# A change to a kernel

A Trainium2 kernel in Tile for eight cores. Each change is traced through the code before it is run; then its result is given, and at the end why.

## The inputs

From the reference program:

~~~python
kernel_name = 'mk_xattn_ffn_d1_seqx_r4_47affe'
~~~

The reference program's inputs, by name, type and shape, before any split over the cores:

~~~text
x: bfloat16 [16, 128, 512]
ctx_2048: bfloat16 [16, 128, 512]
L0_xattn_w: bfloat16 [512]
L0_xattn_u: bfloat16 [512]
L0_ffn_gate_w: bfloat16 [512, 16]
L0_ffn_gate_b: bfloat16 [16]
L0_ffn_ew1: bfloat16 [16, 512, 128]
L0_ffn_eb1: bfloat16 [16, 128]
L0_ffn_ew2: bfloat16 [16, 128, 512]
L0_ffn_eb2: bfloat16 [16, 512]
L0_ffn_sw1: bfloat16 [2, 512, 2048]
L0_ffn_sb1: bfloat16 [2, 2048]
L0_ffn_sw2: bfloat16 [2, 2048, 512]
L0_ffn_sb2: bfloat16 [2, 512]
~~~

## The kernel

This version passes the check below.

~~~python
import concourse.bass as bass
import concourse.tile as tile
from concourse import mybir
from concourse.masks import make_identity
from concourse.libnrt import (
    PhysicalAddress,
    get_dma_mask_from_physical,
    logical_to_physical_core_id,
)
FP = mybir.dt.float32
BF = mybir.dt.bfloat16
U32 = mybir.dt.uint32
ALU = mybir.AluOpType
AF = mybir.ActivationFunctionType
ET = mybir.EngineType
D = 512
E = 16
HS = 2048
T = 128
NB = 2
AHEAD = 2
EPS = 1e-5
def input_shard_spec():
    ax = ("core_a", "core_b", "hbm")
    return {"x": (ax, None, None), "ctx_2048": (ax, None, None)}
def kernel(tc: tile.TileContext, ins: dict, outs: list) -> None:
    nc = tc.nc
    out = outs[0][:]
    ins = {k: v[:] for k, v in ins.items()}
    groups = [list(range(8))]
    with (
        tc.sbuf_pool(name="const", bufs=1) as cp,
        tc.sbuf_pool(name="weights", bufs=1) as wp,
        tc.sbuf_pool(name="act", bufs=1) as ap,
        tc.sbuf_pool(name="hid", bufs=8) as hp,
        tc.psum_pool(name="tp", bufs=3) as tp,
        tc.psum_pool(name="hps", bufs=3) as hps,
        tc.psum_pool(name="accp", bufs=1) as accp,
    ):
        recv0 = cp.tile([128, 8, D], BF, name="recv0")
        recv1 = [cp.tile([128, 8, D // 2], BF, name=f"recv1{i}") for i in range(2)]
        with tc.collective(
            replica_groups=groups, shared_outs=[recv0[:], recv1[0][:], recv1[1][:]], sems=3
        ) as cc:
            body(tc, nc, ins, out, cp, wp, ap, hp, tp, hps, accp, recv0, recv1, cc)
def body(tc, nc, ins, out, cp, wp, ap, hp, tp, hps, accp, recv0, recv1, cc):
    V, A, G, S, P = nc.vector, nc.scalar, nc.gpsimd, nc.sync, nc.tensor
    TM = mybir.AxisListType.X
    def loads():
        t = {}
        t["x"] = [cp.tile([T, D], BF, name=f"x{b}") for b in range(NB)]
        t["c"] = [cp.tile([T, D], BF, name=f"c{b}") for b in range(NB)]
        S.dma_start(out=t["x"][0][:], in_=ins["x"][0])
        wu = cp.tile([128, 2, 4], BF, name="wu")
        A.dma_start(out=wu[:, 0, :], in_=ins["L0_xattn_w"].rearrange("(p c) -> p c", c=4))
        S.dma_start(out=t["x"][1][:], in_=ins["x"][1])
        S.dma_start(out=t["c"][0][:], in_=ins["ctx_2048"][0])
        A.dma_start(out=wu[:, 1, :], in_=ins["L0_xattn_u"].rearrange("(p c) -> p c", c=4))
        S.dma_start(out=t["c"][1][:], in_=ins["ctx_2048"][1])
        t["wu"] = wu
        bias_rows = cp.tile([48, 128], BF, name="bias_rows")
        gw = cp.tile([128, 4, E], BF, name="gw")
        b2 = cp.tile([128, D], BF, name="b2")
        G.memset(b2[:], 0.0)
        gb = cp.tile([1, E], BF, name="gb")
        t.update(bias_rows=bias_rows, gw=gw, b2=b2, gb=gb)
        w1 = [
            wp.tile([128, 4, 4, 128], BF, name=f"w1_{g}") for g in range(12)
        ]
        w2 = [wp.tile([128, 4, D], BF, name=f"w2_{g}") for g in range(12)]
        def load1(g):
            if g < 8:
                s, j = g // 4, g % 4
                S.dma_start(
                    out=w1[g][:].rearrange("p c j h -> p c (j h)"),
                    in_=ins["L0_ffn_sw1"][s, :, j * 512 : (j + 1) * 512].rearrange(
                        "(p c) h -> p c h", c=4
                    ),
                )
            else:
                e = (g - 8) * 4
                S.dma_start(
                    out=w1[g][:].rearrange("p e c h -> p e (c h)"),
                    in_=ins["L0_ffn_ew1"][e : e + 4].rearrange("e (p c) h -> p e (c h)", c=4),
                )
        def load2(g):
            if g < 8:
                s, j = g // 4, g % 4
                S.dma_start(
                    out=w2[g][:],
                    in_=ins["L0_ffn_sw2"][s, j * 512 : (j + 1) * 512, :].rearrange(
                        "(j p) d -> p j d", p=128
                    ),
                )
            else:
                e = (g - 8) * 4
                S.dma_start(
                    out=w2[g][:], in_=ins["L0_ffn_ew2"][e : e + 4].rearrange("e p d -> p e d")
                )
        for g in range(12):
            load1(g)
            if g == 0:
                S.dma_start(
                    out=gw[:], in_=ins["L0_ffn_gate_w"].rearrange("(p c) e -> p c e", c=4)
                )
                S.dma_start(out=gb[:], in_=ins["L0_ffn_gate_b"].unsqueeze(0))
                S.dma_start(out=b2[0:16, :], in_=ins["L0_ffn_eb2"])
                S.dma_start(out=b2[16:18, :], in_=ins["L0_ffn_sb2"])
            if g == 1:
                S.dma_start(
                    out=bias_rows[0:32, :],
                    in_=ins["L0_ffn_sb1"].rearrange("s (j p) -> (s j) p", p=128),
                )
                S.dma_start(out=bias_rows[32:48, :], in_=ins["L0_ffn_eb1"])
            if AHEAD <= g < 8:
                load2(g - AHEAD)
            elif g > 8:
                load2(g - AHEAD - 1)
        for g in range(12 - AHEAD - 1, 12):
            load2(g)
        t["w1"], t["w2"] = w1, w2
        return t
    def consts(t):
        k = {}
        idf = cp.tile([128, 128], FP, name="idf")
        make_identity(nc, idf[:])
        idb = cp.tile([128, 128], BF, name="idb")
        G.tensor_copy(out=idb[:], in_=idf[:])
        nhalf = cp.tile([128, 1], FP, name="nhalf")
        G.memset(nhalf[:], -0.5)
        eps = cp.tile([128, 1], FP, name="eps")
        G.memset(eps[:], EPS)
        nidf = cp.tile([128, 128], FP, name="nidf")
        G.tensor_scalar_mul(out=nidf[:], in0=idf[:], scalar1=-1.0)
        ones = cp.tile([128, T], FP, name="ones")
        V.memset(ones[:], 1.0)
        k.update(ones=ones, idf=idf, idb=idb, nhalf=nhalf, eps=eps, nidf=nidf)
        return k
    def consts1(t, k):
        wuf = cp.tile([128, 2, 4], FP, name="wuf")
        G.tensor_copy(out=wuf[:], in_=t["wu"][:])
        uw = cp.tile([128, 4], FP, name="uw")
        G.tensor_add(out=uw[:], in0=wuf[:, 0, :], in1=wuf[:, 1, :])
        nuw = cp.tile([128, 4], FP, name="nuw")
        G.tensor_scalar_mul(out=nuw[:], in0=uw[:], scalar1=-1.0)
        duw = cp.tile([128, 2, 128], FP, name="duw")
        for c in range(2):
            G.tensor_scalar_mul(out=duw[:, c, :], in0=k["idf"][:], scalar1=uw[:, 2 + c : 3 + c])
        oio = cp.tile([128, 130], FP, name="oio")
        G.memset(oio[:], 1.0)
        G.tensor_copy(out=oio[:, 1:129], in_=k["idf"][:])
        k.update(wuf=wuf, uw=uw, nuw=nuw, duw=duw, oio=oio)
    def consts2(k):
        ebase = cp.tile([128, E], FP, name="ebase")
        G.memset(ebase[:], 2.718281828459045)
        iot = cp.tile([128, E], FP, name="iot")
        G.iota(iot[:], pattern=[[1, E]], base=0, channel_multiplier=0,
               allow_small_or_imprecise_dtypes=True)
        ones1 = cp.tile([1, 128], BF, name="ones1")
        G.memset(ones1[:], 1.0)
        c18 = [cp.tile([128, T], BF, name=f"c18_{b}") for b in range(NB)]
        for b in range(NB):
            G.memset(c18[b][:], 0.0)
            G.memset(c18[b][0:32, :], 1.0)
        k.update(ebase=ebase, iot=iot, ones1=ones1, c18=c18)
    x1p, xT, xlo = [None] * NB, [None] * NB, [None] * NB
    class Wkv:
        def __init__(self, b):
            self.b = b
            n = f"_{b}"
            first = b == 0
            self.ob = ap.tile([128, 4, T + 1], FP, name="ob" + n)
            self.qp = [ap.tile([128, 2, 2 * T + 1], FP, name=f"qp{h}" + n) for h in range(2)]
            G.memset(self.ob[:, :, 0:1], 0.0 if first else -1e38)
            for h in range(2):
                G.memset(self.qp[h][:, :, 0:1], 0.0)
            self.rr = [ap.tile([128, 4, 2, T], FP, name=f"rr{h}" + n) for h in range(2)]
            if first:
                for h in range(2):
                    G.memset(self.rr[h][:, 0::2, :, 0:1], 0.0)
                    G.memset(self.rr[h][:, 1::2, :, 0:1], 1.0)
            self.gm = [
                ap.tile([128, 2, T], FP, name=f"gm{h}" + n) for h in range(1 if first else 2)
            ]
            self.ev = [ap.tile([128, 2, T], FP, name=f"ev{h}" + n) for h in range(2)]
            self.den = [ap.tile([128, 2, T], FP, name=f"den{h}" + n) for h in range(2)]
            self.num = [ap.tile([128, 2, T], FP, name=f"num{h}" + n) for h in range(2)]
            self.vT = ap.tile([128, 4, T], FP, name="vT" + n)
            self.kn = ap.tile([T, 4, 128], FP, name="kn" + n)
            self.mv = [ap.tile([128, 2], FP, name=f"mv{i}" + n) for i in range(2)]
            self.rs = [ap.tile([128, 1], FP, name=f"rs{i}" + n) for i in range(2)]
            self.st = ap.tile([128, 4, 6], FP, name="st" + n)
            self.x1 = cp.tile([T, 4, 128], FP, name="x1" + n)
            self.hi = cp.tile([128, 4, T], BF, name="xhi" + n)
            self.lo = cp.tile([128, 4, T], BF, name="xlo" + n)
            x1p[b], xT[b], xlo[b] = self.x1, self.hi, self.lo
            self.yps = []
        def rstd(self, i, act=False):
            if act:
                rs = self.rs[i][:]
                A.activation(out=rs, in_=self.mv[i][:, 1:2], func=AF.Ln, bias=K["eps"][:])
                A.activation(out=rs, in_=rs, func=AF.Exp, scale=-0.5)
                return
            V.tensor_scalar_add(out=self.mv[i][:, 1:2], in0=self.mv[i][:, 1:2], scalar1=EPS)
            G.tensor_tensor(out=self.rs[i][:], in0=self.mv[i][:, 1:2], in1=K["nhalf"][:], op=ALU.pow)
        def ln_stats(self):
            V.bn_stats(out=self.st[:, 0, :], in_=L["x"][self.b][:])
        def ln_aggr(self):
            V.bn_aggr(out=self.mv[0][:], in_=self.st[:, 0, :])
        def ln_bias(self):
            nm = self.xnm = ap.tile([T, 1], FP, name=f"xnm_{self.b}")
            G.tensor_scalar(
                out=nm[:], in0=self.mv[0][:, 0:1], scalar1=self.rs[0][:], scalar2=-1.0,
                op0=ALU.mult, op1=ALU.mult,
            )
        def ln_norm(self):
            xv = L["x"][self.b][:].rearrange("t (p c) -> t c p", c=4)
            for lo, hi in ((0, 1), (1, 2), (2, 4)):
                V.tensor_scalar(
                    out=self.kn[:, lo:hi], in0=xv[:, lo:hi],
                    scalar1=self.mv[0][:, 0:1], scalar2=self.rs[0][:],
                    op0=ALU.subtract, op1=ALU.mult,
                )
        def ln_norm_act(self, h):
            xv = L["x"][self.b][:].rearrange("t (p c) -> t c p", c=4)
            cs = slice(2 * h, 2 * h + 2)
            A.activation(
                out=self.kn[:, cs], in_=xv[:, cs], func=AF.Identity,
                bias=self.xnm[:], scale=self.rs[0][:],
            )
        def v_trans(self):
            vps = tp.tile([128, 4, T], BF, name="tp")
            cv = L["c"][self.b][:].rearrange("t (p c) -> t c p", c=4)
            for c in range(4):
                P.transpose(vps[:, c, :], cv[:, c, :], K["idb"][:])
            return vps
        def v_copy(self, vps):
            A.copy(out=self.vT[:], in_=vps[:])
        def k_trans(self):
            if self.b:
                kk = accp.tile([128, 4, T], FP, name="accB")
                self.k = [kk[:, c, :] for c in range(4)]
            else:
                k0 = hps.tile([128, T], FP, name="hps")
                k1 = hps.tile([128, T], FP, name="hps")
                k2 = tp.tile([128, 2, T], FP, name="tp")
                self.k = [k0[:], k1[:], k2[:, 0, :], k2[:, 1, :]]
                g0, g2 = self.gm[0], accp.tile([128, 2, T], FP, name="accB")
                self.g2 = g2
                self.g = [g0[:, 0, :], g0[:, 1, :], g2[:, 0, :], g2[:, 1, :]]
                for c in range(4):
                    P.transpose(self.k[c], self.kn[:, c, :], K["idf"][:])
                z = self.z = accp.tile([128, 2, T], FP, name="accA")
                self.g_start(2)
                for c in range(2):
                    P.matmul(
                        z[:, c, :], lhsT=self.kn[:, 2 + c, :], rhs=K["idf"][:],
                        start=(c == 0), stop=False,
                    )
                return
            for c in range(4):
                P.transpose(self.k[c], self.kn[:, c, :], K["idf"][:])
        def oscan(self, c):
            V.tensor_tensor_scan(
                out=self.ob[:, c, 1:], data0=self.k[c],
                data1=K["wuf"][:, 0, c : c + 1].to_broadcast([128, T]), initial=-1e38,
                op0=ALU.max, op1=ALU.add,
            )
        def gamma(self, c):
            V.tensor_sub(
                out=self.gm[c // 2][:, c % 2, :], in0=self.k[c], in1=self.ob[:, c, 0:T]
            )
        def relu_state(self, h):
            rr, gm = self.rr[h], self.gm[h]
            V.tensor_scalar(out=rr[:, 0], in0=gm[:], scalar1=0.0, scalar2=None, op0=ALU.max)
            V.tensor_scalar(out=rr[:, 1], in0=gm[:], scalar1=-1.0, scalar2=0.0, op0=ALU.mult, op1=ALU.max)
        def gamma_pe(self, c):
            P.matmul(
                self.g[c], lhsT=K["nidf"][:], rhs=self.ob[:, c, 0:T], start=False, stop=(c != 2)
            )
        def z_pe(self):
            for c in range(2):
                P.matmul(
                    self.z[:, c, :], lhsT=K["nidf"][:], rhs=self.ob[:, 2 + c, 0:T],
                    start=False, stop=(c == 1),
                )
        def z_uw(self):
            for c in range(2):
                P.matmul(
                    self.z[:, c, :], lhsT=K["duw"][:, c, :], rhs=K["ones"][:], start=False, stop=False
                )
        def exp_z(self):
            r = self.rr[1]
            A.activation(out=r[:, 3, :, 1:T], in_=self.z[:, :, 1:T], func=AF.Relu, scale=-1.0)
            A.activation(out=r[:, 2, :, 1:T], in_=self.z[:, :, 1:T], func=AF.Exp, scale=-1.0)
            A.activation(out=r[:, 3, :, 1:T], in_=r[:, 3, :, 1:T], func=AF.Exp, scale=-1.0)
        def g_start(self, c):
            P.matmul(
                self.g[c], lhsT=self.kn[:, c, :], rhs=K["idf"][:], start=(c != 3), stop=False
            )
        def exps(self, h, i, bias):
            sgn = -1.0 if i % 2 == 0 else 1.0
            for c in range(2):
                cc_ = 2 * h + c
                kw = {"bias": K["nuw" if i % 2 == 0 else "uw"][:, cc_ : cc_ + 1]} if bias else {}
                A.activation(
                    out=self.rr[h][:, i, c, 1:T], in_=self.g[cc_][:, 1:T], func=AF.Exp, scale=sgn, **kw
                )
        def exp_s(self, h):
            src = self.g2 if h else self.gm[0]
            for cs in ((slice(0, 2),) if h else (slice(0, 1), slice(1, 2))):
                for i, sgn in ((0, -1.0), (1, 1.0)):
                    A.activation(
                        out=self.rr[h][:, i, cs, 1:T], in_=src[:, cs, 1:T], func=AF.Exp, scale=sgn
                    )
        def cap(self, h, lo=0, hi=2):
            rr = self.rr[h]
            V.tensor_scalar_min(out=rr[:, lo:hi], in0=rr[:, lo:hi], scalar1=1.0)
        def capped(self, h, i, out, in1, op):
            V.scalar_tensor_tensor(
                out=out, in0=self.f(self.rr[h][:, i]), scalar=1.0, in1=in1, op0=ALU.min, op1=op
            )
        def relu_c(self):
            for c in range(2):
                G.tensor_scalar(
                    out=self.rr[0][:, 3, c, 1:T], in0=self.gm[0][:, c, 1:T],
                    scalar1=K["uw"][:, c : c + 1], scalar2=0.0, op0=ALU.add, op1=ALU.min,
                )
        def exp_c(self):
            r3 = self.rr[0][:, 3]
            A.activation(out=r3[:, :, 1:T], in_=r3[:, :, 1:T], func=AF.Exp)
        def ap0(self, h):
            self.capped(h, 2, self.f(self.ev[h][:]), self.qp[h][:, 1, 0 : 2 * T], ALU.mult)
        def cap_c(self, h, c):
            rr = self.rr[h]
            V.tensor_scalar_min(out=rr[:, 0:2, c], in0=rr[:, 0:2, c], scalar1=1.0)
        def scan_c(self, h, c):
            rr = self.rr[h]
            V.tensor_tensor_scan(
                out=self.qp[h][:, 0, 1 + c * T : 1 + c * T + T], data0=rr[:, 0, c], data1=rr[:, 1, c],
                initial=0.0, op0=ALU.mult, op1=ALU.add,
            )
        def aq_c(self, h, c):
            V.scalar_tensor_tensor(
                out=self.den[h][:, c], in0=self.rr[h][:, 2, c], scalar=1.0,
                in1=self.qp[h][:, 0, c * T : c * T + T], op0=ALU.min, op1=ALU.mult,
            )
        def ap_c(self, h, c):
            V.scalar_tensor_tensor(
                out=self.ev[h][:, c], in0=self.rr[h][:, 2, c], scalar=1.0,
                in1=self.qp[h][:, 1, c * T : c * T + T], op0=ALU.min, op1=ALU.mult,
            )
        def den_pe(self, h):
            d = hps.tile([128, 2 * T], FP, name="hps")
            P.matmul(d[:], lhsT=K["idf"][:], rhs=self.f(self.rr[h][:, 3]), start=True, stop=False)
            P.matmul(d[:], lhsT=K["idf"][:], rhs=self.f(self.den[h][:]), start=False, stop=True)
            r = self.f(self.den[h][:])
            A.activation(out=r, in_=d[:], func=AF.Ln)
            A.activation(out=r, in_=r, func=AF.Exp, scale=-1.0)
        def aq0(self, h):
            self.capped(h, 2, self.f(self.den[h][:]), self.qp[h][:, 0, 0 : 2 * T], ALU.mult)
        def den0(self, h):
            d = self.den[h]
            V.tensor_add(out=d[:], in0=d[:], in1=self.rr[h][:, 3])
        def wv0(self, h):
            G.tensor_mul(out=self.num[h][:], in0=self.rr[h][:, 3], in1=self.vT[:, 2 * h : 2 * h + 2])
        def wvr0(self, h):
            for c in range(2):
                G.tensor_mul(
                    out=self.num[h][:, c], in0=self.num[h][:, c], in1=self.den[h][:, c]
                )
        def ar0(self, h):
            r2 = self.f(self.rr[h][:, 2])
            self.capped(h, 2, r2, self.f(self.den[h][:]), ALU.mult)
        def arp0(self, h, cs):
            qv = self.qp[h][:, 1, 0 : 2 * T].rearrange("p (c t) -> p c t", c=2)
            V.tensor_mul(out=self.ev[h][:, cs], in0=self.rr[h][:, 2, cs], in1=qv[:, cs])
        def exp_state(self, h):
            A.activation(out=self.rr[h][:, 0:2], in_=self.rr[h][:, 0:2], func=AF.Exp, scale=-1.0)
        def relu_bonus(self, h, c):
            rr, gm = self.rr[h], self.gm[h]
            cc_ = 2 * h + c
            V.tensor_scalar(
                out=rr[:, 2, c, :], in0=gm[:, c, :], scalar1=K["uw"][:, cc_ : cc_ + 1],
                scalar2=0.0, op0=ALU.add, op1=ALU.max,
            )
            V.scalar_tensor_tensor(
                out=rr[:, 3, c, :], in0=rr[:, 2, c, :], scalar=K["uw"][:, cc_ : cc_ + 1],
                in1=gm[:, c, :], op0=ALU.subtract, op1=ALU.subtract,
            )
        def relu_pool(self, h):
            for c in range(2):
                cc_ = 2 * h + c
                G.tensor_scalar(
                    out=self.rr[h][:, 2, c, :], in0=self.gm[h][:, c, :],
                    scalar1=K["uw"][:, cc_ : cc_ + 1], scalar2=0.0, op0=ALU.add, op1=ALU.max,
                )
        def relu_act(self, h, which=(2, 3)):
            rr, gm = self.rr[h], self.gm[h]
            for i, sgn, bias in ((2, 1.0, "uw"), (3, -1.0, "nuw")):
                if i not in which:
                    continue
                for c in range(2):
                    cc_ = 2 * h + c
                    A.activation(
                        out=rr[:, i, c, :], in_=gm[:, c, :], func=AF.Relu, scale=sgn,
                        bias=K[bias][:, cc_ : cc_ + 1],
                    )
        def exp_bonus(self, h):
            rr = self.rr[h]
            A.activation(out=rr[:, 2:4], in_=rr[:, 2:4], func=AF.Exp, scale=-1.0)
        def pool_ev(self, h):
            G.tensor_mul(out=self.ev[h][:], in0=self.rr[h][:, 1], in1=self.vT[:, 2 * h : 2 * h + 2])
        def pool_wv(self, h):
            G.tensor_mul(out=self.num[h][:], in0=self.rr[h][:, 3], in1=self.vT[:, 2 * h : 2 * h + 2])
        def f(self, t):
            return t.rearrange("p c t -> p (c t)")
        def scan(self, h, i):
            rr = self.rr[h]
            d1 = rr[:, 1] if i == 0 else self.ev[h][:]
            V.tensor_tensor_scan(
                out=self.qp[h][:, i, 1:], data0=self.f(rr[:, 0]), data1=self.f(d1), initial=0.0,
                op0=ALU.mult, op1=ALU.add,
            )
        def aq(self, h):
            V.tensor_mul(
                out=self.f(self.den[h][:]), in0=self.f(self.rr[h][:, 2]), in1=self.qp[h][:, 0, 0 : 2 * T]
            )
        def den_(self, h, eng):
            rr = self.rr[h]
            d = self.den[h]
            eng.tensor_add(out=d[:], in0=d[:], in1=rr[:, 3])
        def recip(self, h, act):
            d = self.den[h]
            if act:
                A.activation(out=d[:], in_=d[:], func=AF.Ln)
                A.activation(out=d[:], in_=d[:], func=AF.Exp, scale=-1.0)
            else:
                V.reciprocal(out=d[:], in_=d[:])
        def ap(self, h):
            V.tensor_mul(
                out=self.f(self.ev[h][:]), in0=self.f(self.rr[h][:, 2]), in1=self.qp[h][:, 1, 0 : 2 * T]
            )
        def num_(self, h):
            self.ap(h)
            self.wvadd(h)
        def wvadd(self, h, cs=slice(0, 2), eng=V):
            eng.tensor_add(out=self.num[h][:, cs], in0=self.num[h][:, cs], in1=self.ev[h][:, cs])
        def y_pool(self, h):
            G.tensor_mul(out=self.num[h][:], in0=self.num[h][:], in1=self.den[h][:])
        def y_(self, h, cs=(0, 1)):
            for c in cs:
                V.tensor_mul(out=self.num[h][:, c], in0=self.num[h][:, c], in1=self.den[h][:, c])
        def x_add(self, h):
            y = tp.tile([T, 258], FP, name="tp")
            if not h:
                self.yt2 = []
            self.yt2.append(y)
            self.yps.append(y[:].rearrange("t (c p) -> t c p", c=2)[:, :, 0:128])
            xv = L["x"][self.b][:].rearrange("t (p c) -> t c p", c=4)
            P.matmul(y[:], lhsT=wz[:, 0:128], rhs=wz[:], start=True, stop=False)
            P.matmul(self.yps[h], lhsT=K["idb"][:], rhs=xv[:, 2 * h : 2 * h + 2], start=False, stop=False)
        def y_add(self, h, c, src, stop):
            oc, ic = (128, 0) if c else (0, 1)
            P.matmul(
                self.yt2[h][:, oc : oc + 129], lhsT=src[h][:, c, :], rhs=K["oio"][:, ic : ic + 129],
                start=False, stop=stop,
            )
        def stats2(self, h):
            for c in range(2):
                V.bn_stats(out=self.st[:, 2 * h + c, :], in_=self.yps[h][:, c, :])
        def y_x1(self, h, parts=(0, 1)):
            if 0 in parts:
                self.yt = tp.tile([T, 2, 128], FP, name="tp")
                for c in range(2):
                    P.transpose(self.yt[:, c, :], self.num[h][:, c, :], K["idf"][:])
            if 1 not in parts:
                return
            y = self.yt
            cs = slice(2 * h, 2 * h + 2)
            V.tensor_add(
                out=self.x1[:, cs], in0=y[:], in1=L["x"][self.b][:].rearrange("t (p c) -> t c p", c=4)[:, cs]
            )
            V.bn_stats(out=self.st[:, h, :], in_=self.x1[:, cs].rearrange("t c p -> t (c p)"))
            self.yps.append(self.x1[:, cs])
        def x1_copy(self, h):
            A.copy(out=self.x1[:, 2 * h : 2 * h + 2], in_=self.yps[h][:])
        def ln2(self, n, act=False):
            V.bn_aggr(out=self.mv[1][:], in_=self.st[:, 0:n].rearrange("t s x -> t (s x)"))
            self.rstd(1, act)
        def ln2_norm(self):
            mean, rs = self.mv[1][:, 0:1], self.rs[1][:]
            for h in range(2):
                V.tensor_scalar(
                    out=self.kn[:, 2 * h : 2 * h + 2], in0=self.yps[h][:],
                    scalar1=mean, scalar2=rs, op0=ALU.subtract, op1=ALU.mult,
                )
        def mean_first(self):
            self.mx = ap.tile([T, 1], FP, name="mx")
            self.nmx = ap.tile([T, 1], FP, name="nmx")
            V.tensor_scalar(
                out=self.mx[:], in0=self.yt2[0][:, 128:129], scalar1=1.0 / D,
                scalar2=self.mv[0][:, 0:1], op0=ALU.mult, op1=ALU.add,
            )
            G.tensor_scalar_mul(out=self.nmx[:], in0=self.mx[:], scalar1=-1.0)
        def center_first(self):
            n = f"_{self.b}"
            s23 = self.yt2[1][:, 128:129]
            mean = ap.tile([T, 1], FP, name="mean" + n)
            nm = ap.tile([T, 1], FP, name="nm" + n)
            self.xc = ap.tile([128, 4, T], BF, name="xc" + n)
            V.tensor_scalar(
                out=mean[:], in0=s23, scalar1=1.0 / D, scalar2=self.mx[:], op0=ALU.mult, op1=ALU.add
            )
            A.activation(out=nm[:], in_=s23, func=AF.Identity, scale=-1.0 / D, bias=self.nmx[:])
            for c in range(2):
                V.tensor_scalar(
                    out=self.kn[:, c], in0=self.yps[0][:, c, :], scalar1=mean[:], scalar2=None,
                    op0=ALU.subtract,
                )
            A.activation(out=self.kn[:, 2:4], in_=self.yps[1][:], func=AF.Identity, bias=nm[:])
            n0 = hps.tile([128, T], FP, name="hps")
            n1 = accp.tile([128, T], FP, name="accA")
            n2 = tp.tile([128, 2, T], FP, name="tp")
            self.nps = [n0[:], n1[:], n2[:, 0, :], n2[:, 1, :]]
            self.n2 = n2
            for c in range(4):
                P.transpose(self.nps[c], self.kn[:, c, :], K["idf"][:])
        def center_copy(self, c):
            V.tensor_copy(out=self.xc[:, c], in_=self.nps[c])
        def rstd_first(self):
            n = f"_{self.b}"
            var, rs = self.mv[1][:, 1:2], self.rs[1][:]
            rsb = ap.tile([T, 128], FP, name="rsb" + n)
            self.rsp = ap.tile([128, T], FP, name="rsp" + n)
            self.xn = ap.tile([128, 4, T], FP, name="xn" + n)
            self.rsb = rsb
            V.bn_aggr(out=self.mv[1][:], in_=self.st[:].rearrange("t s x -> t (s x)"))
            A.activation(out=rs, in_=var, func=AF.Ln, bias=K["eps"][:])
            A.activation(out=rsb[:], in_=rs.to_broadcast([T, 128]), func=AF.Exp, scale=-0.5)
        def rsp_first(self):
            rp = hps.tile([128, T], FP, name="hps")
            rsb = self.rsb
            P.transpose(rp[:], rsb[:], K["idf"][:])
            A.copy(out=self.rsp[:], in_=rp[:])
        def scale(self, out, c):
            V.tensor_mul(out=out[:, c], in0=self.nps[c], in1=self.rsp[:])
        def scale_first(self):
            for c in range(4):
                self.scale(self.hi, c)
        def low_first(self):
            V.tensor_mul(
                out=self.xn[:, 2:4], in0=self.n2[:],
                in1=self.rsp[:].unsqueeze(1).to_broadcast([128, 2, T]),
            )
            for h in range(2):
                cs = slice(2 * h, 2 * h + 2)
                G.tensor_sub(out=self.lo[:, cs], in0=self.xn[:, cs], in1=self.hi[:, cs])
        def n_trans(self):
            self.nps = []
            for h in range(2):
                n = tp.tile([128, 2, T], FP, name="tp")
                self.nps.append((2 * h, 2 * h + 2, n[:]))
                for c in range(2):
                    P.transpose(n[:, c, :], self.kn[:, 2 * h + c, :], K["idf"][:])
                V.tensor_copy(out=self.hi[:, 2 * h : 2 * h + 2], in_=n[:])
        def low(self):
            for lo, hi, n in self.nps:
                src = self.hi[:, lo] if hi - lo == 1 else self.hi[:, lo:hi]
                dst = self.lo[:, lo] if hi - lo == 1 else self.lo[:, lo:hi]
                V.tensor_sub(out=dst, in0=n, in1=src)
    cbc = [None] * NB
    acc = {}
    def warm_t(src, n):
        ps = hps.tile([128, 128], FP, name="hps")
        for _ in range(n):
            P.transpose(ps[:], src, K["idf"][:])
    def warm(n):
        ps = hps.tile([128, 4, T], FP, name="hps")
        for _ in range(n):
            P.matmul(ps[:].rearrange("p c t -> p (c t)"), lhsT=K["idb"][:], rhs=L["x"][0][:], start=True, stop=True)
    class Router:
        def __init__(self, b):
            self.b = b
        def logits(self):
            b = self.b
            gw, gb = L["gw"], L["gb"]
            lg = tp.tile([T, E], FP, name="tp")
            for i, src in enumerate((xT[b], xlo[b])):
                for c in range(4):
                    P.matmul(lg[:], lhsT=src[:, c, :], rhs=gw[:, c, :], start=(i == 0 and c == 0), stop=False)
            P.matmul(lg[:], lhsT=K["ones1"][:], rhs=gb[:], start=False, stop=True)
            self.lg = lg
        def top(self, act):
            n = f"_{self.b}"
            l = ap.tile([T, E], FP, name="l" + n)
            V.tensor_copy(out=l[:], in_=self.lg[:])
            yield
            m8 = ap.tile([T, 8], FP, name="m8" + n)
            V.max(out=m8[:], in_=l[:])
            yield
            l0 = ap.tile([T, E], FP, name="l0" + n)
            V.tensor_scalar(out=l0[:], in0=l[:], scalar1=m8[:, 0:1], scalar2=None, op0=ALU.subtract)
            ex = ap.tile([T, E], FP, name="ex" + n)
            self.l0, self.ex = l0, ex
            if not act:
                G.tensor_tensor(out=ex[:], in0=K["ebase"][:], in1=l0[:], op=ALU.pow)
            i8 = ap.tile([T, 8], U32, name="i8" + n)
            V.max_index(out=i8[:], in_max=m8[:], in_values=l[:])
            yield
            i2 = ap.tile([T, 2], FP, name="i2" + n)
            V.tensor_copy(out=i2[:], in_=i8[:, 0:2])
            yield
            mk = ap.tile([T, 2, E], FP, name="mk" + n)
            iot = K["iot"]
            V.tensor_scalar(out=mk[:, 0], in0=iot[:], scalar1=i2[:, 0:1], scalar2=None, op0=ALU.is_equal)
            V.tensor_scalar(out=mk[:, 1], in0=iot[:], scalar1=i2[:, 1:2], scalar2=None, op0=ALU.is_equal)
            yield
            V.tensor_add(out=mk[:, 0], in0=mk[:, 0], in1=mk[:, 1])
            self.mk = mk
        def gate(self):
            n = f"_{self.b}"
            ex = self.ex
            sm = ap.tile([T, 1], FP, name="sm" + n)
            V.reduce_sum(out=sm[:], in_=ex[:], axis=TM)
            yield
            V.reciprocal(out=sm[:], in_=sm[:])
            yield
            cw = ap.tile([T, E], FP, name="cw" + n)
            V.scalar_tensor_tensor(
                out=cw[:], in0=ex[:], scalar=sm[:], in1=self.mk[:, 0], op0=ALU.mult, op1=ALU.mult
            )
            self.cw = cw
        def spread(self):
            cps = tp.tile([E, T], FP, name="tp")
            P.transpose(cps[:], self.cw[:], K["idf"][:])
            V.tensor_copy(out=K["c18"][self.b][0:16, :], in_=cps[:])
        def bcast(self):
            b = self.b
            c18 = K["c18"][b]
            scr = nc.dram_tensor(f"cscr{b}", [E, T], BF)
            G.dma_start(out=scr[:, :], in_=c18[0:16, :])
            bc = cp.tile([128, E, T], BF, name=f"cbc{b}")
            G.dma_start(
                out=bc[:].rearrange("p e t -> p (e t)"),
                in_=scr[:, :].rearrange("e t -> (e t)").partition_broadcast(128),
            )
            cbc[b] = bc
    hs = {}
    def mm1(b, g, between=None):
        raw = b == 0 and g < 2
        if b == 0 and g in (1, 2, 8):
            ps = tp.tile([128, 4, T], FP, name="tp")
        else:
            ps = hps.tile([128, 4, T], FP, name="hps")
        w1 = L["w1"]
        order = [(j, c) for j in range(4) for c in range(4)]
        first = b == 0 and g < 3
        x = m0.xc if raw else xT[b]
        if first:
            order.sort(key=lambda jc: jc[1])
        for n, (j, c) in enumerate(order):
            if n == 6 and between:
                between()
            lhs = w1[g][:, c, j, :] if g < 8 else w1[g][:, j, c, :]
            P.matmul(
                ps[:, j, :], lhsT=lhs, rhs=x[:, c, :],
                start=(n == 0 if first else c == 0), stop=(n == 15 if first else c == 3),
            )
        hs[b, g] = [ps, None]
    def act(b, g):
        ps, _ = hs[b, g]
        h = hp.tile([128, 4, T], BF, name="h")
        if b == 0 and g < 2:
            hf = ap.tile([128, 4, T], FP, name=f"hf{g}")
            for j in range(4):
                V.tensor_mul(out=hf[:, j, :], in0=ps[:, j, :], in1=m0.rsp[:])
                if (g, j) == (0, 0):
                    m0.scale(m0.xn, 0)
            ps = hf
        for j in range(4):
            A.activation(
                out=h[:, j, :], in_=ps[:, j, :], func=AF.Gelu, bias=K["b1"][:, g * 4 + j : g * 4 + j + 1]
            )
        hs[b, g][1] = h
    def comb(g):
        if g >= 8:
            e = (g - 8) * 4
            h = hs[1, g][1]
            V.tensor_mul(out=h[:], in0=h[:], in1=cbc[1][:, e : e + 4, :])
    started = set()
    def mm2(b, g):
        for i in range(b + 1):
            mm2h(b, g, i)
    def mm2h(b, g, i):
        h = hs[b, g][1]
        n = D // (b + 1)
        cs = slice(i * n, i * n + n)
        if (b, i) not in acc:
            acc[b, i] = accp.tile([T, n], FP, name="accB" if b and not i else "accA")
        last = 11 if b else 7
        if g == last - 1:
            P.matmul(acc[b, i][:], lhsT=K["c18"][b][:], rhs=L["b2"][:, cs], start=False, stop=False)
        for j in range(4):
            P.matmul(
                acc[b, i][:], lhsT=h[:, j, :], rhs=L["w2"][g][:, j, cs],
                start=((b, i) not in started), stop=(g == last and j == 3),
            )
            started.add((b, i))
    res = [cp.tile([T, D], FP, name=f"res{i}") for i in range(2)]
    def shared0():
        V.tensor_add(
            out=res[0][:].rearrange("t (p c) -> t p c", c=4),
            in0=acc[0, 0][:].rearrange("t (p c) -> t p c", c=4),
            in1=x1p[0][:].rearrange("t c p -> t p c"),
        )
    def experts0(g, extra):
        h = hs[0, g][1]
        for j in range(4):
            e = (g - 8) * 4 + j
            o = tp.tile([T, D], FP, name="tp")
            P.matmul(o[:], lhsT=h[:, j, :], rhs=L["w2"][g][:, j, :], start=True, stop=True)
            r = res[(e + 1) % 2]
            if e == 0:
                V.tensor_scalar_mul(out=r[:], in0=o[:], scalar1=r0.cw[:, e : e + 1])
            else:
                V.scalar_tensor_tensor(
                    out=r[:], in0=o[:], scalar=r0.cw[:, e : e + 1], in1=r[:], op0=ALU.mult, op1=ALU.add
                )
            next(extra, None)
        if g == 11:
            V.tensor_add(out=recv0[:, 0, :], in0=res[0][:], in1=res[1][:])
    def finish(b, i, recv, sem):
        n = D // (b + 1)
        lo, hi = i * n, i * n + n
        o = recv[:, 0, :]
        if b:
            V.tensor_add(
                out=o.rearrange("t (p c) -> t p c", c=4),
                in0=acc[b, i][:].rearrange("t (p c) -> t p c", c=4),
                in1=x1p[b][:, :, lo // 4 : hi // 4].rearrange("t c p -> t p c"),
            )
        for arm in tc.SwitchCoreId([ET.Pool, ET.SP], n=512):
            me = int(arm) % 128
            rank = arm.logical % 8
            if rank:
                dst = logical_to_physical_core_id(
                    arm.logical - rank, arm.node_id_4, trn_type="TRN2"
                )
                pa = PhysicalAddress.from_phys(dst, node_id=arm.node_id_4)
                cc.remote_dma(
                    recv[:, rank, :], o, remote_sem=sem,
                    pid=pa.pnc, routing_id=pa.rid,
                    dma_engine_mask=get_dma_mask_from_physical(me, dst),
                )
            else:
                inc = sum(
                    bin(get_dma_mask_from_physical(
                        logical_to_physical_core_id(arm.logical + r, arm.node_id_4, trn_type="TRN2"), me
                    )).count("1")
                    for r in range(1, 8)
                )
                cc.wait_entry_barrier(synchronizes=[recv[:]])
                cc.wait_inc(sem, inc, acquire=[recv[:]])
                ov = out.rearrange("(r b) t d -> b t r d", b=NB)
                S.dma_start(out=ov[b, :, :, lo:hi], in_=recv[:])
    r0, r1 = Router(0), Router(1)
    LAG = 4
    if True:
        def chain1():
            m1.gamma(1)
            m0.low_first()
            m1.oscan(2)
            m1.relu_state(0)
            m1.oscan(3)
            m1.relu_bonus(0, 0)
            m1.gamma(2)
            m1.gamma(3)
            m1.relu_bonus(0, 1)
            m1.relu_state(1)
            yield
            yield
            yield
            r0.logits()
            top = r0.top(True)
            next(top)
            m1.relu_bonus(1, 0)
            next(top)
            m1.relu_bonus(1, 1)
            next(top)
            A.preload_act_table_set("natural_log_exp_and_others")
            m1.exp_state(0)
            m1.exp_bonus(0)
            A.activation(out=r0.ex[:], in_=r0.l0[:], func=AF.Exp)
            m1.exp_state(1)
            m1.exp_bonus(1)
            for h in range(2):
                m1.pool_ev(h)
                m1.pool_wv(h)
            m1.scan(0, 0)
            m1.aq(0)
            gate = r0.gate()
            m1.den_(0, V)
            m1.recip(0, True)
            A.preload_act_table_set("gelu_and_others")
            next(gate)
            next(top)
            next(gate)
            for _ in top:
                pass
            m1.scan(1, 0)
            next(gate, None)
            m1.aq(1)
            m1.scan(0, 1)
            m1.den_(1, V)
            m1.ap(0)
            m1.scan(1, 1)
            m1.wvadd(0)
            m1.ap(1)
            m1.y_(0)
            m1.wvadd(1)
            m1.recip(1, False)
            yield
            yield
            yield
            r0.spread()
            m1.y_(1)
            yield
            m1.y_x1(0)
            yield
            m1.y_x1(1)
            m1.ln2(2)
            m1.ln2_norm()
            yield
            m1.n_trans()
            m1.low()
            yield
        def router1():
            r1.logits()
            yield from r1.top(False)
            yield
            yield
            yield from r1.gate()
            yield
            r1.spread()
            r1.bcast()
            yield
        ch = chain1()
        rt = router1()
        def second(b, g):
            if b:
                comb(g)
                mm2(b, g)
            elif g < 8:
                mm2(b, g)
            else:
                experts0(g, rt)
                if g == 11:
                    finish(0, 0, recv0, cc.sems[0])
        seq = [(0, g) for g in range(12)] + [(1, g) for g in range(12)]
        def step(i):
            if i:
                mm1(*seq[i])
                act(*seq[i])
    with tc.manual_schedule():
        L = loads()
        A.preload_act_table_set("natural_log_exp_and_others")
        wz = cp.tile([128, 258], BF, name="wz")
        V.memset(wz[:], 0.0)
        wps = hps.tile([128, 128], FP, name="hps")
        def warm0(n):
            for _ in range(n):
                P.matmul(wps[:], lhsT=wz[:, 0:128], rhs=wz[:, 0:128], start=True, stop=True)
        K = consts(L)
        warm0(31)
        m0 = Wkv(0)
        m1 = Wkv(1)
        m0.ln_stats()
        m0.ln_aggr()
        m0.rstd(0, True)
        m1.ln_stats()
        consts1(L, K)
        m0.ln_norm()
        vps = m0.v_trans()
        m0.v_copy(vps)
        m0.k_trans()
        m1.ln_aggr()
        m1.rstd(0, True)
        m1.ln_bias()
        m0.oscan(0)
        m0.oscan(1)
        m0.gamma(0)
        m0.gamma(1)
        m0.g_start(3)
        m0.z_uw()
        m0.oscan(2)
        m0.gamma_pe(2)
        m0.oscan(3)
        m0.gamma_pe(3)
        m0.z_pe()
        m0.exp_s(0)
        m0.relu_c()
        m0.cap_c(0, 0)
        m0.cap_c(0, 1)
        m0.exps(0, 2, True)
        m0.exp_s(1)
        m0.exp_c()
        m0.exp_z()
        m0.pool_ev(0)
        vps = m1.v_trans()
        m1.v_copy(vps)
        m0.scan_c(0, 0)
        m0.scan_c(0, 1)
        m0.aq_c(0, 0)
        m0.cap(1)
        m0.aq_c(0, 1)
        m0.wv0(0)
        warm_t(K["idf"][:], 5)
        m0.den_pe(0)
        m1.ln_norm_act(0)
        m0.pool_ev(1)
        m0.scan_c(1, 0)
        m0.scan_c(1, 1)
        m0.wv0(1)
        m0.aq_c(1, 0)
        m0.aq_c(1, 1)
        m0.x_add(0)
        m0.x_add(1)
        m0.den_pe(1)
        m0.wvr0(0)
        m0.scan(0, 1)
        m0.scan(1, 1)
        m0.ar0(0)
        m0.ap0(1)
        m0.arp0(0, slice(0, 2))
        m0.wvadd(1, slice(0, 1))
        m0.wvadd(1, slice(1, 2), G)
        m0.y_(1, (1, 0))
        bps = hps.tile([128, 48], BF, name="hps")
        P.transpose(bps[:], L["bias_rows"][:], K["idb"][0:48, 0:48])
        b1 = cp.tile([128, 48], FP, name="b1")
        A.copy(out=b1[:], in_=bps[:])
        K["b1"] = b1
        m1.ln_norm_act(1)
        for src in (m0.num, m0.ev):
            for c in range(2):
                m0.y_add(0, c, src, c == 1 and src is m0.ev)
        m0.y_add(1, 1, m0.num, False)
        m0.y_add(1, 0, m0.num, True)
        m0.mean_first()
        m0.stats2(0)
        m1.k_trans()
        m0.center_first()
        m0.center_copy(0)
        m0.center_copy(1)
        for c in range(2, 4):
            A.copy(out=m0.xc[:, c], in_=m0.nps[c])
        m0.x1_copy(0)
        m0.stats2(1)
        m0.rstd_first()
        m0.x1_copy(1)
        consts2(K)
        mm1(0, 0)
        mm1(0, 1, m0.rsp_first)
        A.preload_act_table_set("gelu_and_others")
        m1.oscan(0)
        m1.oscan(1)
        m1.gamma(0)
        m0.scale_first()
        act(0, 0)
        act(0, 1)
        m0.scale(m0.xn, 1)
        for i in range(2, 5):
            step(i)
        for i in range(1, 8):
            if i > 5:
                step(i)
            elif i == 5:
                act(0, 5)
            if i >= LAG:
                second(*seq[i - LAG])
            if i == 4:
                mm1(0, 5)
            next(ch, None)
        second(0, 4)
        step(8)
        second(0, 5)
        next(ch, None)
        step(9)
        next(ch, None)
        second(0, 6)
        step(10)
        second(0, 7)
        next(ch, None)
        shared0()
        step(11)
    with tc.manual_schedule(engines={ET.Activation, ET.SP, ET.DVE, ET.Pool}):
        for i in range(12, 24):
            step(i)
            if i - LAG < 20:
                second(*seq[i - LAG])
        for g in range(8, 12):
            comb(g)
        for h in range(2):
            for g in range(8, 12):
                mm2h(1, g, h)
            finish(1, h, recv1[h], cc.sems[1 + h])
~~~

## The check

Each version is built for the chip and then run in the instruction-level simulator with its race detector on. The run must end, and the outputs must be finite and agree with the reference within bounds. A version can fail by a data race, a semaphore race, a deadlock, NaN or inf, wrong values, a read of memory that it has not written, or a refusal by the build. The simulator fills memory that was never written with NaN and refuses most reads of bytes that still belong to an earlier tile. Tile gives a tile its slot at its first write; tiles of one tag take their slots in the order in which the code first writes them, while other ready work may be reordered; a deadlock over slots is found when the kernel is built. The race detector takes semaphore waits and drains, with what follows from them, as order. Queue order serves between TensorE's matmuls and transposes, except in the row-tile case below; on another engine it does not order a compute instruction's write after an earlier compute instruction's read, whatever the distance. It also counts as data races, when nothing orders them, two engines on one PSUM bank and 32-partition quadrant, reads included; two matmuls from different row tiles of one tiling mode into one bank and quadrant; and two Pool instructions in which different Q7 cores both read or both write the same 16 partitions, the cores being counted from each operand's start partition. A wait on an engine's compute instruction covers its earlier compute instructions. Most reads of SBUF or PSUM bytes last written under another tensor's name are refused, padding included.

## Change 1, to the kernel above

~~~diff
--- before.py
+++ after.py
@@ -981,23 +981,26 @@
                 second(*seq[i - LAG])
             if i == 4:
                 mm1(0, 5)
-            next(ch, None)
+            if i < 7:
+                next(ch, None)
         second(0, 4)
+        next(ch, None)
         step(8)
         second(0, 5)
-        next(ch, None)
         step(9)
         next(ch, None)
         second(0, 6)
         step(10)
+        next(ch, None)
         second(0, 7)
-        next(ch, None)
         shared0()
         step(11)
+        experts0(8, iter(()))
+        next(ch, None)
     with tc.manual_schedule(engines={ET.Activation, ET.SP, ET.DVE, ET.Pool}):
         for i in range(12, 24):
             step(i)
-            if i - LAG < 20:
+            if 12 < i < 20 + LAG:
                 second(*seq[i - LAG])
         for g in range(8, 12):
             comb(g)
~~~

### Trace

1. Hunks in order.
 - Loop `for i in range(1, 8)`: `next(ch, None)` now runs only for i = 1..6.
 - Later `next(ch, None)` calls sit after `second(0, 4)`, `step(9)`, `step(10)` and a new `experts0(8, iter(()))`. Touched: tag `tp`, `c18[0]`, m1's `num`/`x1`/`hi`/`lo`, and `res`.
 - The guard `12 < i < 20 + LAG` drops `second(0, 8)` at i = 12, so `rt` gets no advance from group 8.

2. Count of `ch`. `chain1` has ten yields: one after `relu_state(1)`, two empty ones, one after `recip(1, False)`, two more empty ones, then one each after `y_(1)`, `y_x1(0)`, `ln2_norm` and `low`. New advances: 6 in the loop, then 1 + 1 + 1 + 1 = 10. The old code had 7 + 3 = 10. The whole chain still runs.

3. Where the segments land. Segment 4 (logits to `recip(1, False)`) stays at i = 4. Segment 7 (`r0.spread`, `m1.y_(1)`) now follows `second(0, 4)`. Segment 8 follows `step(9)`, segment 9 follows `step(10)`, and segment 10 (`n_trans`, `low`) follows `experts0(8)`.

4. Does anything read `c18[0]` before `spread` fills rows 0:16? In `mm2h` the reader is guarded by `g == last - 1`, so for b = 0 it is g = 6, at `second(0, 6)`. Segment 7 precedes that in code, so the dependency points from the copy to the matmul.

5. Operands of the early `experts0(8)`.
 - `hs[0, 8][1]` is set by `act` in `step(8)`.
 - `r0.cw` is set by the third `next(gate, None)` in segment 4.
 - `res[0]` is first written by `shared0()`, two calls earlier. e = 0 writes `res[1]` with `tensor_scalar_mul`; e = 1 accumulates onto `res[0]`; e = 2 and e = 3 follow on `res[1]` and `res[0]`.
 - `w2[8]` comes from `load2(8)`, traced in `loads()`; TensorE waits for that DMA, and nothing in the SP queue ahead of it depends on this matmul.

6. Is xT[1] written before its readers? `n_trans` and `low` come after `experts0(8)` but before `step(12)`, whose `mm1(1, 0)` reads `xT[1]`. `r1.logits` reads `xT[1]` and `xlo[1]` in the first advance of `rt`. Under the old code that advance came at e = 0; now it comes at e = 4, i = 13. Both follow segment 10.

7. Does `rt` still finish with only 12 advances (g = 9, 10, 11, four each)? By hand: 1 logits and the copy of `l`; 2 `max`; 3 `max_index`; 4 `i2`; 5 `mk`; 6 the mask add, then a plain yield; 7 the second plain yield; 8 `reduce_sum`; 9 `reciprocal`; 10 `cw`, then a yield; 11 `spread` and `bcast`. Eleven are needed, the last after e = 14; the twelfth, after e = 15, only ends the generator. So `cbc[1]` and the filled `c18[1]` exist before `finish(0, ...)`. Their first readers are `comb(8)` after the loop and `mm2h(1, 10, h)`. In the loop, `second(1, 0..7)` calls `comb` with g < 8, which does nothing.

8. The second loop. i = 12 runs only `step(12)`; i = 13, 14, 15 run groups 9, 10, 11; i = 16..23 run `(1, 0)` to `(1, 7)`. The upper bound 24 never cuts a trip, matching the old condition. No group is lost or doubled.

9. Slots. `tp` has three. In the first block: `cps`, the `mm1(0, 8)` tile, two `yt` tiles, four `o` tiles, two `n` tiles. Each is consumed by code traced before the third following tile: `c18` copy, `act(0, 8)`, `x1` add, the `tensor_scalar_mul` (e = 0) or `scalar_tensor_tensor`, `low`. In the second block `lg` lies between o4 and o5; the DVE order is o4, copy of `lg`, o5, o6, so o6 (three after o4) needs only o4 freed, and o7 needs `lg`, already copied. At the end `cps` follows o14, and its copy precedes the `recv0` add. Tag `h` has eight slots: entry 16 needs entry 8, now freed earlier; entry 17 needs entry 9, read at i = 13. No cycle closes.

10. `bcast` now sits after e = 14, before `finish(0, ...)`. Its two Pool DMAs are traced ahead of the switch and depend only on `c18[1]` and each other, so no arm's wait blocks them. `acc[1, 1]` on `accA` still starts after `shared0()`.

11. New engine neighbours: DVE runs `experts0(8)` and then `low`; these touch disjoint SBUF, and their PSUM tiles are tracked by Tile. Each sum keeps its operation order, so values are unchanged.

12. Weighing: the riskiest access is `comb(8)` reading `cbc[1]`, closed by the eleventh advance after e = 14. No fault was found; the forecast is a pass.

Verdict before the run: it passes the check (chance of passing: 90 in 100).

### Result

The version passed the check.

## Why change 1 passed

A near version read memory that it had not written, or went out of bounds:

~~~text
concourse.bass_interp.WorkerFailure: Worker process crashed during simulation: 1 (exit code 1), 2 (exit code 1), 3 (exit code 1), 4 (exit code 1), 5 (exit code 1), 6 (exit code 1), 7 (exit code 1), 8 (exit code 1)
Worker 1 raised RuntimeError: Attempt to read data for sbuf tensor xhi_1_298 (id: 94) accessed memory that's uninitialized
(The other workers' errors are in this exception's `raised`, and on stderr.)
~~~

From that version to this one:

~~~diff
--- before.py
+++ after.py
@@ -996,5 +996,5 @@
         shared0()
         step(11)
-        second(0, 8)
+        experts0(8, iter(()))
         next(ch, None)
     with tc.manual_schedule(engines={ET.Activation, ET.SP, ET.DVE, ET.Pool}):
~~~

The exposed place is the read of `xT[1]` by router 1. `chain1` fills that buffer (`self.hi`, named `xhi_1`) only in its tenth segment, in `m1.n_trans()`, which the last `next(ch, None)` runs. The change puts group 8's experts just before that call. `experts0` advances whatever generator it receives through `next(extra, None)`, and the first advance of `rt` is `r1.logits()`, whose first matmuls read `xT[b]` with b = 1. Passing `iter(())` makes the four advances empty, so `rt` first moves at e = 4, when i = 13, after `m1.n_trans()` and `m1.low()`.

The near version differs only in calling `second(0, 8)`, which is `experts0(g, rt)`. There `r1.logits()` is traced at e = 0, before any write of `xhi_1`, and a dependency cannot point to a write that comes later in the code. The message refuses a read of the uninitialized `xhi_1_298`. It names no instruction; the reader is likely the first logits matmul, since `xT[b]` precedes `xlo[b]` in the loop. The deciding rule, no read of unwritten memory, comes from the check and the message.

The twelve remaining advances still complete `router1`, so `cbc[1]` exists before `comb(8)`.

On a chip. No chip run of this version is shown, and a pass in the simulator leaves that open.

The trace in hindsight. One clause of step 7 is false, without bearing on the result: the first reader of the filled `c18[1]` is not `mm2h(1, 10, h)` but the first DMA of `r1.bcast()`, `in_=c18[0:16, :]`, which is traced after `r1.spread()` in the same advance. Step 6 decided it: the first advance of `rt` moved from e = 0 to e = 4, behind segment 10. Step 7 closed the other half: groups 9, 10 and 11 give 3 × 4 = 12 advances, and `router1` reaches `r1.bcast()` on the eleventh. The recount of `ch`, 6 + 4 = 10 against ten yields, holds. Step 12 named `comb(8)` reading `cbc[1]` as the riskiest access; the near run shows the `xT[1]` read was at least as exposed, and step 6 had already closed it. The pass settles step 9's slot order and step 10's Pool order for the build and simulator only. No step rested on left-out lines.

To carry over. When a block that advances a generator is moved earlier, list what each advance emits and check that its operands are written earlier in the code; if advances are dropped, count that the rest still finish the generator before its last product is read.
